# A change to a kernel

A Trainium2 kernel in raw Bass for eight cores. Each change is traced through the code before it is run; then its result is given, and at the end why.

## The inputs

The reference program's inputs, by name, type and shape, before any split over the cores:

~~~text
x: float32 [16, 512, 256]
adj: float32 [16, 512, 512]
nodemask: float32 [16, 512]
L0_gnn_Wq_w: float32 [256, 256]
L0_gnn_Wq_b: float32 [256]
L0_gnn_Wk_w: float32 [256, 256]
L0_gnn_Wk_b: float32 [256]
L0_gnn_Wv_w: float32 [256, 256]
L0_gnn_Wv_b: float32 [256]
L1_gnn_Wqk: float32 [256, 512]
L1_gnn_Wv: float32 [256, 256]
~~~

## The kernel

This version passes the check below.

~~~python
from contextlib import ExitStack
import numpy as np
import concourse.bass as bass
from concourse import mybir
F32 = mybir.dt.float32
F32R = mybir.dt.float32r
ALU = mybir.AluOpType
ACT = mybir.ActivationFunctionType
AX_X = mybir.AxisListType.X
CORES = 8
P = 128
LN_EPS = 1e-5
DMA = 16
class Graph:
    def __init__(self, number):
        self.number = number
    def count(self, per, k):
        return self.number * per + k
def graph_layers_kernel(nc, x, adj, adjT, nodemask, wq_cols, wk, wvT, bv, wqkT, wv1, out):
    B, N, D = x.shape
    T = N // P
    KD = D // P
    VC = D + 2
    C_BK = KD * (D + 1)
    C_MASK = C_BK + KD
    INV_SCALE = 1.0 / float(D) ** 0.5
    WARM_UPS = 19
    assert T == 4 and KD == 2 and B == 2 and wq_cols.shape[1] == C_MASK + B * T
    x_rows = x.rearrange("b (t p) d -> b p t d", p=P)
    adj_rows = adj.rearrange("b (t p) j -> b p t j", p=P)
    adjT_rows = adjT.rearrange("b (t p) i -> b p t i", p=P)
    out_rows = out.rearrange("b (t p) d -> b p t d", p=P)
    first, second = Graph(0), Graph(1)
    with ExitStack() as ctx:
        def sb(name, shape, dt=F32):
            return ctx.enter_context(nc.sbuf_tensor(name, shape, dt))
        def sem(name):
            return ctx.enter_context(nc.semaphore(name))
        def f32(t):
            return t.bitcast(F32)
        ps = ctx.enter_context(nc.psum_tensor("ps", [P, 8, 512], F32))
        BANK_WARM, BANK_BIAS, BANK_BQBK, BANK_M0, BANK_M1 = 5, 4, 0, 6, 1
        BANK_TR = 0
        BANK_SPROJ = (2, 6)
        BANK_S2PROJ = (6, 2)
        BANK_V = (4, 5, 6, 7)
        BANK_S = (2, 3, 4, 5)
        BANK_PV = (0, 1, 2, 3)
        BANK_S2 = ((4, 5, 6, 7), (5, 6, 0, 2))
        BANK_V2 = ((4, 1, 3, 2), (5, 6, 4, 0))
        BANK_SMALL = 7
        m1_psum_rows = ps[:, BANK_M1, :].rearrange("p (k d) -> p k d", k=KD)
        def small(n, col, width):
            at = n.number * 256 + col
            return ps[:, BANK_SMALL, at:at + width]
        MAX_COL, SUM_COL = P, P + 8
        def score_bank(t):
            return ps[:, BANK_S[t]]
        def v2_tile(n, t):
            return ps[:, BANK_V2[n.number][t], 0:D]
        ident, ones, neg_half = sb("ident", [P, P]), sb("ones", [P, P]), sb("neg_half", [P, T])
        wk_sb, wq_sb = sb("wk_sb", [P, KD * D]), sb("wq_sb", [P, C_MASK + B * T])
        wk_rows = wk_sb[:].rearrange("p (k d) -> p k d", k=KD)
        wq_bq = wq_sb[:, 0:C_BK].rearrange("p (k d) -> p k d", k=KD)
        bk_col, mask_col = wq_sb[:, C_BK:C_MASK], wq_sb[:, C_MASK:C_MASK + B * T]
        mask_scaled = sb("mask_scaled", [P, B, T])
        bqbk_1, bqbk_col = sb("bqbk_1", [P, 1]), sb("bqbk_col", [P, 1])
        wvT_sb, wqkT_sb, wv1_sb = sb("wvT_sb", [P, KD, D]), sb("wqkT_sb", [P, 2 * KD, D]), sb("wv1_sb", [P, KD, D])
        bv_all = sb("bv_all", [P, D])
        M0h, M0l = sb("M0h", [P, KD, D], F32R), sb("M0l", [P, KD, D], F32R)
        wqkh, wqkl = sb("wqkh", [P, 2 * KD, D], F32R), sb("wqkl", [P, 2 * KD, D], F32R)
        M1h, M1l = sb("M1h", [P, KD, D], F32R), sb("M1l", [P, KD, D], F32R)
        Wvh, Wvl = sb("Wvh", [P, KD, VC], F32R), sb("Wvl", [P, KD, VC], F32R)
        W1h, W1l = sb("W1h", [P, KD, D], F32R), sb("W1l", [P, KD, D], F32R)
        sbias, bqbk = sb("sbias", [P, KD]), sb("bqbk", [P, 1])
        x_in = [sb(f"x_in{i}", [P, T, D]) for i in range(B)]
        adjT_in = [sb(f"adjT_in{i}", [P, T, N]) for i in range(B)]
        adj_in = [sb(f"adj_in{i}", [P, T, N]) for i in range(B)]
        mask_all = [sb(f"mask_all{i}", [P, N]) for i in range(B)]
        x1 = [sb(f"x1_{i}", [P, T, D]) for i in range(B)]
        hT = [(sb(f"hTh{i}", [P, KD, N], F32R), sb(f"hTl{i}", [P, KD, N], F32R)) for i in range(B)]
        h2T = [(sb("h2Th0", [P, KD, N], F32R), sb("h2Tl0", [P, KD, N], F32R)), hT[0]]
        soft = [sb(f"soft{i}", [P, T]) for i in range(B)]
        xn, xn2 = sb("xn", [P, T, D]), sb("xn2", [P, T, D])
        sTh, sTl = sb("sTh", [P, KD, N], F32R), sb("sTl", [P, KD, N], F32R)
        s2Th, s2Tl = sb("s2Th", [P, KD, N], F32R), sb("s2Tl", [P, KD, N], F32R)
        vh, vl = sb("vh", [P, T, VC], F32R), sb("vl", [P, T, D], F32R)
        e_row = sb("e_row", [P, T])
        Ph, Pl = sb("Ph", [P, T, N], F32R), sb("Pl", [P, T, N], F32R)
        row_inv = sb("row_inv", [P, T])
        st1, st2 = sb("st1", [P, T, 6]), sb("st2", [P, T, 6])
        mom1, mom2 = sb("mom1", [P, 4, T]), sb("mom2", [P, 4, T])
        ve1, ve2 = sb("ve1", [P, T]), sb("ve2", [P, T])
        rstd1, rstd2 = sb("rstd1", [P, T]), sb("rstd2", [P, T])
        mean1 = sb("mean1", [P, T])
        nmr1, nmr2 = sb("nmr1", [P, T]), sb("nmr2", [P, T])
        w_products = sb("w_products", [P, T, N])
        w_log = [sb(f"w_log{i}", [P, T]) for i in range(B)]
        max4, neg_max4, neg_max = sb("max4", [T, 1]), sb("neg_max4", [T, P]), sb("neg_max", [P, 1])
        w_exp, w_sum, w_inv = sb("w_exp", [P, T]), sb("w_sum", [P, 1]), sb("w_inv", [P, 1])
        sv = sb("sv", [P, T, D])
        x_landed = [[sem(f"x_landed0{part}") for part in "ab"], [sem("x_landed1")]]
        adjT_landed = [sem(f"adjT_landed{i}") for i in range(B)]
        adj_landed = [sem(f"adj_landed{i}") for i in range(B)]
        mask_landed = [sem(f"mask_landed{i}") for i in range(B)]
        w0_landed, wqk_landed = sem("w0_landed"), sem("wqk_landed")
        wv_landed, wv1_landed, bv_landed = sem("wv_landed"), sem("wv1_landed"), sem("bv_landed")
        ones_ready, const_ready, v_ones = sem("ones_ready"), sem("const_ready"), sem("v_ones")
        mask_ready, bqbk_ready = sem("mask_ready"), sem("bqbk_ready")
        m0_psum, m0h_ready, m0_ready = sem("m0_psum"), sem("m0h_ready"), sem("m0_ready")
        wvh_ready, wvcol_ready, wv_ready = sem("wvh_ready"), sem("wvcol_ready"), sem("wv_ready")
        bias_psum, bias_ready = sem("bias_psum"), sem("bias_ready")
        wqkh_ready, wqkl_ready = sem("wqkh_ready"), sem("wqkl_ready")
        m1_psum, m1h_ready, m1_ready = sem("m1_psum"), sem("m1h_ready"), sem("m1_ready")
        w1h_ready, w1_ready = sem("w1h_ready"), sem("w1_ready")
        stats1, moments1, var1 = sem("stats1"), sem("moments1"), sem("var1")
        var1_half, rstd1_half = sem("var1_half"), sem("rstd1_half")
        rstd1_ready, nmr1_ready, mean1_ready = sem("rstd1_ready"), sem("nmr1_ready"), sem("mean1_ready")
        xn_by_dve, xn_by_act, xbv_ready = sem("xn_by_dve"), sem("xn_by_act"), sem("xbv_ready")
        hT_psum, hTh_ready, hTl_ready = sem("hT_psum"), sem("hTh_ready"), sem("hTl_ready")
        sT_psum, sTh_ready, sTl_ready = sem("sT_psum"), sem("sTh_ready"), sem("sTl_ready")
        v_psum, vh_ready, vl_ready, e_ready = sem("v_psum"), sem("vh_ready"), sem("vl_ready"), sem("e_ready")
        s_psum, exp_ready, p_ready = sem("s_psum"), sem("exp_ready"), sem("p_ready")
        ph_ready, pl_ready = sem("ph_ready"), sem("pl_ready")
        pv_psum, inv_ready, x1_ready = sem("pv_psum"), sem("inv_ready"), sem("x1_ready")
        stats2, moments2, var2 = sem("stats2"), sem("moments2"), sem("var2")
        rstd2_ready, nmr2_ready = sem("rstd2_ready"), sem("nmr2_ready")
        xn2_by_dve, xn2_by_act = sem("xn2_by_dve"), sem("xn2_by_act")
        h2T_psum, h2Th_ready, h2Tl_ready = sem("h2T_psum"), sem("h2Th_ready"), sem("h2Tl_ready")
        s2T_psum, s2Th_ready, s2Tl_ready = sem("s2T_psum"), sem("s2Th_ready"), sem("s2Tl_ready")
        adjm_ready, s2_psum, w_ready = sem("adjm_ready"), sem("s2_psum"), sem("w_ready")
        wlogT_psum = sem("wlogT_psum")
        max4_ready, negmax4_ready = sem("max4_ready"), sem("negmax4_ready")
        max_psum, negmax_ready, wexp_ready = sem("max_psum"), sem("negmax_ready"), sem("wexp_ready")
        sum_psum, winv_ready, soft_ready = sem("sum_psum"), sem("winv_ready"), sem("soft_ready")
        v2_psum, sv_ready = [sem(f"v2_psum{i}") for i in range(B)], sem("sv_ready")
        y_by_pool, y_by_dve, stored = sem("y_by_pool"), sem("y_by_dve"), sem("stored")
        X_PARTS, HALVES, TILES1 = (slice(0, 2), slice(2, 4)), (1, 0), (2, 3, 0, 1)
        DVE_XN1 = T - 1
        ACT_XN2 = T // 2
        block = ctx.enter_context(nc.Block())
        @block.sync
        def _(sp):
            sp.dma_start(x_in[0][:, X_PARTS[1]], x_rows[0][:, X_PARTS[1]]).then_inc(x_landed[0][1], DMA)
            sp.wait_ge(const_ready, 3)
            sp.dma_start(wq_sb[:], wq_cols).then_inc(w0_landed, DMA)
            sp.wait_ge(x_landed[0][1], DMA)
            sp.dma_start(wvT_sb[:], wvT.rearrange("(k p) d -> p k d", p=P)).then_inc(wv_landed, DMA)
            sp.dma_start(x_in[1][:], x_rows[1]).then_inc(x_landed[1][0], DMA)
            sp.dma_start(wqkT_sb[:], wqkT.rearrange("(k p) d -> p k d", p=P)).then_inc(wqk_landed, DMA)
            sp.dma_start(bv_all[:], bv.rearrange("(a d) -> a d", a=1).to_broadcast([P, D])).then_inc(bv_landed, DMA)
            sp.dma_start(adjT_in[0][:], adjT_rows[0]).then_inc(adjT_landed[0], DMA)
            for i in range(B):
                if i > 0:
                    sp.dma_start(wv1_sb[:], wv1.rearrange("(k p) d -> p k d", p=P)).then_inc(wv1_landed, DMA)
                    sp.dma_start(adjT_in[i][:], adjT_rows[i]).then_inc(adjT_landed[i], DMA)
                sp.dma_start(mask_all[i][:], nodemask[i:i + 1, :].to_broadcast([P, N])).then_inc(mask_landed[i], DMA)
                sp.dma_start(adj_in[i][:], adj_rows[i]).then_inc(adj_landed[i], DMA)
            stores = 0
            def store(n, tiles):
                sp.dma_start(out_rows[n.number, :, tiles], x1[n.number][:, tiles]).then_inc(stored, DMA)
                return stores + 1
            for tiles in slice(0, 2), slice(2, 3), slice(3, 4):
                sp.wait_ge(y_by_pool, tiles.stop)
                stores = store(first, tiles)
            for tiles in slice(0, 2), slice(2, 3), slice(3, 4):
                sp.wait_ge(y_by_dve, tiles.stop)
                stores = store(second, tiles)
            sp.wait_ge(stored, stores * DMA)
        @block.gpsimd
        def _(pool):
            def power(ve, rstd, var_sem, var_done, rstd_sem):
                pool.wait_ge(var_sem, var_done)
                nc.gpsimd.tensor_tensor(rstd[:], ve[:], neg_half[:], ALU.pow).then_inc(rstd_sem, 1)
            def power_half(half, tiles):
                pool.wait_ge(var1_half, half + 1)
                nc.gpsimd.tensor_tensor(rstd1[:, tiles], ve1[:, tiles], neg_half[:, tiles], ALU.pow).then_inc(rstd1_half, 1)
            def add_value_bias(n):
                nc.gpsimd.tensor_tensor(x_in[n.number][:], x_in[n.number][:],
                                        bv_all[:].rearrange("p (o d) -> p o d", o=1).to_broadcast([P, T, D]),
                                        ALU.add).then_inc(xbv_ready, 1)
            def mask_adjacency(n):
                pool.wait_ge(adj_landed[n.number], DMA)
                pool.wait_ge(mask_landed[n.number], DMA)
                for t in range(T):
                    adj_t = adj_in[n.number][:, t]
                    nc.gpsimd.tensor_tensor(adj_t, adj_t, mask_all[n.number][:], ALU.mult).then_inc(adjm_ready, 1)
            def add_residual(n, t):
                pool.wait_ge(sv_ready, t + 1)
                x1_t = x1[n.number][:, t]
                nc.gpsimd.tensor_tensor(x1_t, sv[:, t], x1_t, ALU.add).then_inc(y_by_pool, 1)
            nc.gpsimd.memset(ones[:], 1.0).then_inc(ones_ready, 1)
            nc.gpsimd.memset(ident[:], 0.0).then_inc(const_ready, 1)
            nc.gpsimd.memset(neg_half[:], -0.5).then_inc(const_ready, 1)
            pool.wait_ge(const_ready, 2)
            nc.gpsimd.affine_select(out=ident[:], in_=ident[:], compare_op=ALU.not_equal, fill=1.0, base=0,
                                    pattern=[[-1, P]], channel_multiplier=1).then_inc(const_ready, 1)
            for half, part in enumerate(HALVES):
                power_half(half, X_PARTS[part])
            power(ve1, rstd1, var1, 1, rstd1_ready)
            pool.wait_ge(bv_landed, DMA)
            pool.wait_ge(xn_by_dve, DVE_XN1)
            pool.wait_ge(xn_by_act, T - DVE_XN1)
            pool.wait_ge(wqkl_ready, 1)
            add_value_bias(first)
            pool.wait_ge(xn_by_act, T - DVE_XN1 + T)
            add_value_bias(second)
            power(ve2, rstd2, var2, 1, rstd2_ready)
            pool.wait_ge(xn2_by_dve, T - ACT_XN2)
            mask_adjacency(first)
            mask_adjacency(second)
            power(ve2, rstd2, var2, 2, rstd2_ready)
            for t in range(T):
                add_residual(first, t)
        @block.scalar
        def _(act):
            def normalise1(n, t):
                act.wait_ge(nmr1_ready, n.count(1, 1))
                nc.scalar.activation(xn[:, t], x_in[n.number][:, t], ACT.Identity, bias=nmr1[:, t:t + 1],
                                     scale=rstd1[:, t:t + 1]).then_inc(xn_by_act, 1)
            def normalise2(n):
                act.wait_ge(nmr2_ready, n.count(1, 1))
                for t in range(ACT_XN2):
                    nc.scalar.activation(xn2[:, t], x1[n.number][:, t], ACT.Identity, bias=nmr2[:, t:t + 1],
                                         scale=rstd2[:, t:t + 1]).then_inc(xn2_by_act, 1)
            def hT_high(n, k):
                act.wait_ge(hT_psum, n.count(KD, k + 1))
                nc.scalar.activation(hT[n.number][0][:, k], ps[:, BANK_TR + k], ACT.Relu).then_inc(hTh_ready, 1)
            def sT_high(n, k):
                act.wait_ge(sT_psum, n.count(KD, k + 1))
                nc.scalar.activation(sTh[:, k], ps[:, BANK_SPROJ[n.number] + k], ACT.Identity, bias=sbias[:, k:k + 1]
                                     ).then_inc(sTh_ready, 1)
            def v_high(n, pair):
                act.wait_ge(v_psum, n.count(T, 2 * pair + 2))
                tiles, banks = slice(2 * pair, 2 * pair + 2), slice(BANK_V[2 * pair], BANK_V[2 * pair] + 2)
                nc.scalar.activation(vh[:, tiles, 0:D], ps[:, banks, 0:D], ACT.Identity).then_inc(vh_ready, 1)
            def exp_scores(n, t):
                act.wait_ge(s_psum, n.count(T, t + 1))
                act.wait_ge(e_ready, n.count(2, t // 2 + 1))
                nc.scalar.activation(score_bank(t), score_bank(t), ACT.Exp, bias=e_row[:, t:t + 1]).then_inc(exp_ready, 1)
            def P_high(n, t):
                act.wait_ge(p_ready, n.count(T, t + 1))
                nc.scalar.activation(Ph[:, t], score_bank(t), ACT.Identity).then_inc(ph_ready, 1)
            def h2T_high(n, k):
                act.wait_ge(h2T_psum, n.count(KD, k + 1))
                nc.scalar.activation(h2T[n.number][0][:, k], ps[:, BANK_TR + k], ACT.Relu).then_inc(h2Th_ready, 1)
            def s2T_high(n, k):
                act.wait_ge(s2T_psum, n.count(KD, k + 1))
                nc.scalar.activation(s2Th[:, k], ps[:, BANK_S2PROJ[n.number] + k], ACT.Identity).then_inc(s2Th_ready, 1)
            def exp_w(n):
                act.wait_ge(negmax_ready, n.count(1, 1))
                nc.scalar.activation(w_exp[:], w_log[n.number][:], ACT.Exp, bias=neg_max[:], accum_out=w_sum[:]
                                     ).then_inc(wexp_ready, 1)
            def softmax(n):
                act.wait_ge(winv_ready, n.count(1, 1))
                nc.scalar.activation(soft[n.number][:], w_exp[:], ACT.Copy, scale=w_inv[:]).then_inc(soft_ready, 1)
            def softmax_v(n, t):
                act.wait_ge(soft_ready, n.count(1, 1))
                act.wait_ge(v2_psum[n.number], t + 1)
                nc.scalar.activation(sv[:, t], v2_tile(n, t), ACT.Copy, scale=soft[n.number][:, t:t + 1]
                                     ).then_inc(sv_ready, 1)
            nc.scalar.dma_start(x_in[0][:, X_PARTS[0]], x_rows[0][:, X_PARTS[0]]).then_inc(x_landed[0][0], DMA)
            act.wait_ge(const_ready, 3)
            nc.scalar.dma_start(wk_sb[:], wk).then_inc(w0_landed, DMA)
            normalise1(first, TILES1[3])
            act.wait_ge(m0_psum, 1)
            nc.scalar.activation(M0h[:], ps[:, BANK_M0:BANK_M0 + KD, 0:D], ACT.Identity).then_inc(m0h_ready, 1)
            hT_high(first, 0)
            hT_high(first, 1)
            act.wait_ge(wv_landed, DMA)
            nc.scalar.activation(Wvh[:, :, 0:D], wvT_sb[:], ACT.Identity).then_inc(wvh_ready, 1)
            act.wait_ge(bias_ready, 1)
            sT_high(first, 0)
            sT_high(first, 1)
            act.wait_ge(wqk_landed, DMA)
            nc.scalar.activation(wqkh[:], wqkT_sb[:], ACT.Identity).then_inc(wqkh_ready, 1)
            normalise1(second, 0)
            v_high(first, 0)
            normalise1(second, 1)
            v_high(first, 1)
            normalise1(second, 2)
            normalise1(second, 3)
            exp_scores(first, 0)
            exp_scores(first, 1)
            P_high(first, 0)
            hT_high(second, 0)
            hT_high(second, 1)
            P_high(first, 1)
            exp_scores(first, 2)
            exp_scores(first, 3)
            P_high(first, 2)
            P_high(first, 3)
            act.wait_ge(m1_psum, 1)
            nc.scalar.activation(M1h[:], m1_psum_rows, ACT.Identity).then_inc(m1h_ready, 1)
            sT_high(second, 0)
            sT_high(second, 1)
            nc.scalar.activation(mask_scaled[:].rearrange("p b t -> p (b t)"), mask_col, ACT.Copy,
                                 scale=INV_SCALE).then_inc(mask_ready, 1)
            v_high(second, 0)
            v_high(second, 1)
            normalise2(first)
            exp_scores(second, 0)
            exp_scores(second, 1)
            P_high(second, 0)
            h2T_high(first, 0)
            h2T_high(first, 1)
            exp_scores(second, 2)
            P_high(second, 1)
            exp_scores(second, 3)
            P_high(second, 2)
            P_high(second, 3)
            s2T_high(first, 0)
            s2T_high(first, 1)
            normalise2(second)
            h2T_high(second, 0)
            h2T_high(second, 1)
            s2T_high(second, 0)
            s2T_high(second, 1)
            exp_w(first)
            softmax(first)
            for t in range(T - 1):
                softmax_v(first, t)
            exp_w(second)
            softmax_v(first, T - 1)
            softmax(second)
        @block.vector
        def _(dve):
            def stats(n, t):
                nc.vector.bn_stats(st1[:, t], x_in[n.number][:, t]).then_inc(stats1, 1)
            def variance(st, mom, ve, stats_sem, stats_done, mom_sem, mom_done, var_sem):
                dve.wait_ge(stats_sem, stats_done)
                nc.vector.tensor_tensor(mom[:, 0], st[:, :, 1], st[:, :, 4], ALU.add).then_inc(mom_sem, 1)
                nc.vector.tensor_tensor(mom[:, 1], st[:, :, 1], st[:, :, 4], ALU.subtract).then_inc(mom_sem, 1)
                nc.vector.scalar_tensor_tensor(out=mom[:, 2], in0=st[:, :, 2], scalar=D * LN_EPS, in1=st[:, :, 5],
                                               op0=ALU.add, op1=ALU.add).then_inc(mom_sem, 1)
                dve.wait_ge(mom_sem, mom_done + 2)
                nc.vector.scalar_tensor_tensor(out=mom[:, 3], in0=mom[:, 1], scalar=0.25, in1=mom[:, 1],
                                               op0=ALU.mult, op1=ALU.mult).then_inc(mom_sem, 1)
                dve.wait_ge(mom_sem, mom_done + 4)
                nc.vector.scalar_tensor_tensor(out=ve, in0=mom[:, 2], scalar=1.0 / D, in1=mom[:, 3],
                                               op0=ALU.mult, op1=ALU.add).then_inc(var_sem, 1)
            def variance1_half(half, tiles):
                variance(st1[:, tiles], mom1[:, :, tiles], ve1[:, tiles], stats1, 2 * half + 2, moments1, 4 * half, var1_half)
            def variance1_second():
                variance(st1[:], mom1[:], ve1[:], stats1, 2 * T, moments1, 8, var1)
            def variance2(n):
                variance(st2[:], mom2[:], ve2[:], stats2, n.count(T, T), moments2, 4 * n.number, var2)
            def neg_mean_rstd(mom, rstd, nmr, rstd_sem, rstd_done, nmr_sem):
                dve.wait_ge(rstd_sem, rstd_done)
                nc.vector.scalar_tensor_tensor(out=nmr[:], in0=mom[:, 0], scalar=-0.5, in1=rstd[:],
                                               op0=ALU.mult, op1=ALU.mult).then_inc(nmr_sem, 1)
            def normalise2(n):
                dve.wait_ge(nmr2_ready, n.count(1, 1))
                for t in range(ACT_XN2, T):
                    nc.vector.tensor_scalar(xn2[:, t], x1[n.number][:, t], rstd2[:, t:t + 1], nmr2[:, t:t + 1],
                                            ALU.mult, ALU.add).then_inc(xn2_by_dve, 1)
            def relu_low(high, low, k, high_sem, low_sem, n):
                dve.wait_ge(high_sem, n.count(KD, k + 1))
                nc.vector.scalar_tensor_tensor(out=low[:, k], in0=ps[:, BANK_TR + k], scalar=0.0, in1=f32(high[:, k]),
                                               op0=ALU.max, op1=ALU.subtract).then_inc(low_sem, 1)
            def hT_low(n, k):
                relu_low(*hT[n.number], k, hTh_ready, hTl_ready, n)
            def h2T_low(n, k):
                relu_low(*h2T[n.number], k, h2Th_ready, h2Tl_ready, n)
            def sT_low(n, k):
                dve.wait_ge(sTh_ready, n.count(KD, k + 1))
                nc.vector.scalar_tensor_tensor(out=sTl[:, k], in0=ps[:, BANK_SPROJ[n.number] + k], scalar=sbias[:, k:k + 1],
                                               in1=f32(sTh[:, k]), op0=ALU.add, op1=ALU.subtract
                                               ).then_inc(sTl_ready, 1)
            def s2T_low(n, k):
                dve.wait_ge(s2Th_ready, n.count(KD, k + 1))
                nc.vector.tensor_tensor(s2Tl[:, k], ps[:, BANK_S2PROJ[n.number] + k], f32(s2Th[:, k]), ALU.subtract
                                        ).then_inc(s2Tl_ready, 1)
            def v_low(n, pair):
                tiles, banks = slice(2 * pair, 2 * pair + 2), slice(BANK_V[2 * pair], BANK_V[2 * pair] + 2)
                dve.wait_ge(vh_ready, n.count(2, pair + 1))
                nc.vector.tensor_tensor(vl[:, tiles], ps[:, banks, 0:D], f32(vh[:, tiles, 0:D]), ALU.subtract
                                        ).then_inc(vl_ready, 1)
                nc.vector.tensor_scalar(e_row[:, tiles], ps[:, banks, D], bqbk[:], None, ALU.add).then_inc(e_ready, 1)
            def weigh(n, t):
                dve.wait_ge(exp_ready, n.count(T, t + 1))
                if t == 0:
                    dve.wait_ge(adjT_landed[n.number], DMA)
                nc.vector.tensor_tensor(score_bank(t), score_bank(t), adjT_in[n.number][:, t], ALU.mult).then_inc(p_ready, 1)
            def P_low(n, t):
                dve.wait_ge(ph_ready, n.count(T, t + 1))
                nc.vector.tensor_tensor(Pl[:, t], score_bank(t), f32(Ph[:, t]), ALU.subtract).then_inc(pl_ready, 1)
            def residual(n, t):
                bank = BANK_PV[t]
                dve.wait_ge(pv_psum, n.count(T, t + 1))
                nc.vector.reciprocal(row_inv[:, t:t + 1], ps[:, bank, D:D + 1]).then_inc(inv_ready, 1)
                dve.wait_ge(inv_ready, n.count(T, t + 1))
                dve.wait_ge(xbv_ready, n.count(1, 1))
                nc.vector.scalar_tensor_tensor(out=x1[n.number][:, t], in0=ps[:, bank, 0:D],
                                               scalar=row_inv[:, t:t + 1], in1=x_in[n.number][:, t],
                                               op0=ALU.mult, op1=ALU.add).then_inc(x1_ready, 1)
                dve.wait_ge(x1_ready, n.count(T, t + 1))
                nc.vector.bn_stats(st2[:, t], x1[n.number][:, t]).then_inc(stats2, 1)
            def row_score(n, t):
                dve.wait_ge(s2_psum, n.count(T, t + 1))
                dve.wait_ge(adjm_ready, n.count(T, t + 1))
                dve.wait_ge(mask_ready, 1)
                nc.vector.tensor_tensor_reduce(out=w_products[:, t], in0=ps[:, BANK_S2[n.number][t]],
                                               in1=adj_in[n.number][:, t], scale=mask_scaled[:, n.number, t:t + 1], scalar=0.0,
                                               op0=ALU.mult, op1=ALU.add, accum_out=w_log[n.number][:, t:t + 1]
                                               ).then_inc(w_ready, 1)
            def tile_maxima(n):
                dve.wait_ge(wlogT_psum, n.count(1, 1))
                nc.vector.tensor_reduce(max4[:], small(n, 0, P)[0:T], AX_X, ALU.max).then_inc(max4_ready, 1)
                dve.wait_ge(max4_ready, n.count(1, 1))
                nc.vector.tensor_scalar(neg_max4[:], small(n, 0, P)[0:T], max4[:], -1.0, ALU.max, ALU.mult
                                        ).then_inc(negmax4_ready, 1)
            def maximum(n):
                dve.wait_ge(max_psum, n.count(1, 1))
                nc.vector.tensor_reduce(neg_max[:], small(n, MAX_COL, T), AX_X, ALU.min).then_inc(negmax_ready, 1)
            def inverse_sum(n):
                dve.wait_ge(sum_psum, n.count(1, 1))
                nc.vector.reciprocal(w_inv[:], small(n, SUM_COL, 1)).then_inc(winv_ready, 1)
            nc.vector.memset(Wvl[:, :, D:VC].bitcast(F32), 0.0)
            nc.vector.memset(Wvh[:, :, D:VC].bitcast(F32), 0.0)
            nc.vector.memset(vh[:, :, D + 1:VC].bitcast(F32), 0.0)
            nc.vector.memset(vh[:, :, D:D + 1].bitcast(F32), 1.0).then_inc(v_ones, 1)
            def normalise_first(t):
                nc.vector.tensor_scalar(xn[:, t], x_in[0][:, t], mean1[:, t:t + 1], rstd1[:, t:t + 1],
                                        ALU.subtract, ALU.mult).then_inc(xn_by_dve, 1)
            for half, part in enumerate(HALVES):
                tiles = X_PARTS[part]
                dve.wait_ge(x_landed[0][part], DMA)
                for t in range(tiles.start, tiles.stop):
                    stats(first, t)
                variance1_half(half, tiles)
                nc.vector.tensor_scalar(mean1[:, tiles], mom1[:, 0, tiles], 0.5, None, ALU.mult).then_inc(mean1_ready, 1)
            dve.wait_ge(rstd1_half, 1)
            dve.wait_ge(mean1_ready, 2)
            normalise_first(TILES1[0])
            normalise_first(TILES1[1])
            dve.wait_ge(rstd1_half, 2)
            nc.vector.scalar_tensor_tensor(out=nmr1[:, TILES1[3]:TILES1[3] + 1], in0=mom1[:, 0, TILES1[3]:TILES1[3] + 1],
                                           scalar=-0.5, in1=rstd1[:, TILES1[3]:TILES1[3] + 1],
                                           op0=ALU.mult, op1=ALU.mult).then_inc(nmr1_ready, 1)
            normalise_first(TILES1[2])
            dve.wait_ge(m0h_ready, 1)
            nc.vector.tensor_tensor(M0l[:], ps[:, BANK_M0:BANK_M0 + KD, 0:D], f32(M0h[:]), ALU.subtract
                                    ).then_inc(m0_ready, 1)
            hT_low(first, 0)
            hT_low(first, 1)
            dve.wait_ge(w0_landed, 2 * DMA)
            nc.vector.tensor_tensor(bqbk_1[:], bk_col[:, 1:2], wq_bq[:, 1, D:D + 1], ALU.mult).then_inc(bqbk_ready, 1)
            dve.wait_ge(m0_psum, 1)
            nc.vector.tensor_copy(Wvh[:, :, D], ps[:, BANK_M0:BANK_M0 + KD, D]).then_inc(wvcol_ready, 1)
            dve.wait_ge(bqbk_ready, 1)
            nc.vector.scalar_tensor_tensor(out=bqbk_col[:], in0=wq_bq[:, 0, D:D + 1], scalar=bk_col[:, 0:1],
                                           in1=bqbk_1[:], op0=ALU.mult, op1=ALU.add).then_inc(bqbk_ready, 1)
            dve.wait_ge(wvcol_ready, 1)
            nc.vector.tensor_tensor(Wvl[:, :, D], ps[:, BANK_M0:BANK_M0 + KD, D], f32(Wvh[:, :, D]), ALU.subtract
                                    ).then_inc(wv_ready, 1)
            dve.wait_ge(bias_psum, 1)
            nc.vector.tensor_copy(sbias[:], ps[:, BANK_BIAS, 0:KD]).then_inc(bias_ready, 1)
            dve.wait_ge(wvh_ready, 1)
            nc.vector.tensor_tensor(Wvl[:, :, 0:D], wvT_sb[:], f32(Wvh[:, :, 0:D]), ALU.subtract).then_inc(wv_ready, 1)
            dve.wait_ge(x_landed[1][0], DMA)
            stats(second, 0)
            stats(second, 1)
            stats(second, 2)
            stats(second, 3)
            dve.wait_ge(bias_psum, 2)
            nc.vector.tensor_copy(bqbk[:], ps[:, BANK_BQBK, 0:1]).then_inc(bias_ready, 1)
            variance1_second()
            sT_low(first, 0)
            neg_mean_rstd(mom1, rstd1, nmr1, rstd1_ready, 1, nmr1_ready)
            sT_low(first, 1)
            dve.wait_ge(wqkh_ready, 1)
            nc.vector.tensor_tensor(wqkl[:], wqkT_sb[:], f32(wqkh[:]), ALU.subtract).then_inc(wqkl_ready, 1)
            v_low(first, 0)
            v_low(first, 1)
            weigh(first, 0)
            weigh(first, 1)
            P_low(first, 0)
            hT_low(second, 0)
            hT_low(second, 1)
            P_low(first, 1)
            weigh(first, 2)
            weigh(first, 3)
            P_low(first, 2)
            P_low(first, 3)
            dve.wait_ge(m1h_ready, 1)
            nc.vector.tensor_tensor(M1l[:], m1_psum_rows, f32(M1h[:]), ALU.subtract).then_inc(m1_ready, 1)
            sT_low(second, 0)
            sT_low(second, 1)
            for t in range(T):
                residual(first, t)
            variance2(first)
            dve.wait_ge(wv1_landed, DMA)
            nc.vector.tensor_copy(W1h[:], wv1_sb[:]).then_inc(w1h_ready, 1)
            v_low(second, 0)
            neg_mean_rstd(mom2, rstd2, nmr2, rstd2_ready, 1, nmr2_ready)
            normalise2(first)
            v_low(second, 1)
            weigh(second, 0)
            weigh(second, 1)
            P_low(second, 0)
            h2T_low(first, 0)
            h2T_low(first, 1)
            weigh(second, 2)
            P_low(second, 1)
            weigh(second, 3)
            P_low(second, 2)
            P_low(second, 3)
            s2T_low(first, 0)
            s2T_low(first, 1)
            for t in range(T):
                residual(second, t)
            variance2(second)
            dve.wait_ge(w1h_ready, 1)
            nc.vector.tensor_tensor(W1l[:], wv1_sb[:], f32(W1h[:]), ALU.subtract).then_inc(w1_ready, 1)
            row_score(first, 0)
            neg_mean_rstd(mom2, rstd2, nmr2, rstd2_ready, 2, nmr2_ready)
            normalise2(second)
            row_score(first, 1)
            row_score(first, 2)
            row_score(first, 3)
            h2T_low(second, 0)
            h2T_low(second, 1)
            tile_maxima(first)
            s2T_low(second, 0)
            maximum(first)
            s2T_low(second, 1)
            inverse_sum(first)
            for t in range(T):
                row_score(second, t)
            tile_maxima(second)
            maximum(second)
            inverse_sum(second)
            dve.wait_ge(soft_ready, second.count(1, 1))
            for t in range(T):
                dve.wait_ge(v2_psum[second.number], t + 1)
                x1_t = x1[second.number][:, t]
                nc.vector.scalar_tensor_tensor(out=x1_t, in0=v2_tile(second, t), scalar=soft[second.number][:, t:t + 1],
                                               in1=x1_t, op0=ALU.mult, op1=ALU.add).then_inc(y_by_dve, 1)
        @block.tensor
        def _(pe):
            HIGH, LOW = 0, 1
            def accumulate(out_ap, pairs, begins=True, ends=True):
                for i, (stationary, moving) in enumerate(pairs):
                    mm = nc.tensor.matmul(out_ap, stationary, moving, start=begins and i == 0,
                                          stop=ends and i == len(pairs) - 1)
                return mm
            def transposed(src, done):
                for k in range(KD):
                    for t in range(T):
                        mm = nc.tensor.transpose(ps[:, BANK_TR + k, t * P:(t + 1) * P], src[:, t, k * P:(k + 1) * P],
                                                 ident[:])
                    mm.then_inc(done, 1)
            def transpose_first_h():
                for i, t in enumerate(TILES1):
                    if i < DVE_XN1:
                        pe.wait_ge(xn_by_dve, i + 1)
                    else:
                        pe.wait_ge(xn_by_act, i + 1 - DVE_XN1)
                    for k in range(KD):
                        mm = nc.tensor.transpose(ps[:, BANK_TR + k, t * P:(t + 1) * P], xn[:, t, k * P:(k + 1) * P],
                                                 ident[:])
                        if i == T - 1:
                            mm.then_inc(hT_psum, 1)
            def transpose_second_h():
                pe.wait_ge(xn_by_act, T - DVE_XN1 + T)
                transposed(xn, hT_psum)
            def transpose_h2(n):
                pe.wait_ge(xn2_by_act, n.count(ACT_XN2, ACT_XN2))
                pe.wait_ge(xn2_by_dve, n.count(T - ACT_XN2, T - ACT_XN2))
                transposed(xn2, h2T_psum)
            def project(n, weight, h, bank, high_sem, low_sem, done):
                (wh, wl), (hh, hl) = weight, h
                def high(k, q, **ends):
                    cols = slice(k * P, (k + 1) * P)
                    accumulate(ps[:, bank + k], [(wh[:, q, cols], hh[:, q]), (wl[:, q, cols], hh[:, q])],
                               begins=q == 0, ends=False)
                def low(k):
                    cols = slice(k * P, (k + 1) * P)
                    accumulate(ps[:, bank + k], [(wh[:, q, cols], hl[:, q]) for q in range(KD)], begins=False
                               ).then_inc(done, 1)
                pe.wait_ge(high_sem, n.count(KD, 1))
                for k in range(KD):
                    high(k, 0)
                pe.wait_ge(high_sem, n.count(KD, 2))
                for k in range(KD):
                    high(k, 1)
                pe.wait_ge(low_sem, n.count(KD, 2))
                for k in range(KD):
                    low(k)
            def values(n, t):
                rows_t = slice(t * P, (t + 1) * P)
                hh, hl = hT[n.number]
                accumulate(ps[:, BANK_V[t], 0:VC],
                           [pair for q in range(KD) for pair in ((hh[:, q, rows_t], Wvh[:, q]),
                                                                 (hh[:, q, rows_t], Wvl[:, q]),
                                                                 (hl[:, q, rows_t], Wvh[:, q]))]).then_inc(v_psum, 1)
            def scores(n, t):
                if t == 0:
                    pe.wait_ge(sTl_ready, n.count(KD, KD))
                if t == 2:
                    pe.wait_ge(e_ready, n.count(2, 1))
                rows_t = slice(t * P, (t + 1) * P)
                hh, hl = hT[n.number]
                accumulate(ps[:, BANK_S[t]],
                           [pair for q in range(KD) for pair in ((sTh[:, q, rows_t], hh[:, q]),
                                                                 (sTh[:, q, rows_t], hl[:, q]),
                                                                 (sTl[:, q, rows_t], hh[:, q]))]).then_inc(s_psum, 1)
            def weighted_values(n, t):
                rows_t = slice(t * P, (t + 1) * P)
                bank = ps[:, BANK_PV[t], 0:VC]
                if t == 0:
                    pe.wait_ge(vl_ready, n.count(2, 2))
                for j in range(T):
                    if t == 0:
                        pe.wait_ge(ph_ready, n.count(T, j + 1))
                    accumulate(bank, [(Ph[:, j, rows_t], vh[:, j])], begins=j == 0, ends=False)
                    accumulate(bank[:, 0:D], [(Ph[:, j, rows_t], vl[:, j])], begins=False, ends=False)
                for j in range(T):
                    if t == 0:
                        pe.wait_ge(pl_ready, n.count(T, j + 1))
                    mm = accumulate(bank, [(Pl[:, j, rows_t], vh[:, j])], begins=False, ends=j == T - 1)
                mm.then_inc(pv_psum, 1)
            def scores2(n, tiles):
                hh, hl = h2T[n.number]
                waits = tiles[0] == 0
                for q in range(KD):
                    if waits:
                        pe.wait_ge(s2Th_ready, n.count(KD, q + 1))
                    for t in tiles:
                        rows_t = slice(t * P, (t + 1) * P)
                        accumulate(ps[:, BANK_S2[n.number][t]], [(hh[:, q, rows_t], s2Th[:, q]), (hl[:, q, rows_t], s2Th[:, q])],
                                   begins=q == 0, ends=False)
                    if waits:
                        pe.wait_ge(s2Tl_ready, n.count(KD, q + 1))
                    for t in tiles:
                        rows_t = slice(t * P, (t + 1) * P)
                        mm = accumulate(ps[:, BANK_S2[n.number][t]], [(hh[:, q, rows_t], s2Tl[:, q])],
                                        begins=False, ends=q == KD - 1)
                        if q == KD - 1:
                            mm.then_inc(s2_psum, 1)
            def values2(n, t):
                rows_t = slice(t * P, (t + 1) * P)
                hh, hl = h2T[n.number]
                accumulate(v2_tile(n, t),
                           [pair for q in range(KD) for pair in ((hh[:, q, rows_t], W1h[:, q]),
                                                                 (hh[:, q, rows_t], W1l[:, q]),
                                                                 (hl[:, q, rows_t], W1h[:, q]))]).then_inc(v2_psum[n.number], 1)
            def values2_beside(n, t, between):
                rows_t = slice(t * P, (t + 1) * P)
                hh, hl = h2T[n.number]
                for q in range(KD):
                    mm = accumulate(v2_tile(n, t), [(hh[:, q, rows_t], W1h[:, q]), (hh[:, q, rows_t], W1l[:, q]),
                                                    (hl[:, q, rows_t], W1h[:, q])], begins=q == 0, ends=q == KD - 1)
                    if q == 0:
                        between()
                mm.then_inc(v2_psum[n.number], 1)
            def log_weights_transposed(n):
                pe.wait_ge(w_ready, n.count(T, T))
                nc.tensor.transpose(small(n, 0, P)[0:T], w_log[n.number][:], ident[:]).then_inc(wlogT_psum, 1)
            def maxima_to_all(n):
                pe.wait_ge(negmax4_ready, n.count(1, 1))
                nc.tensor.transpose(small(n, MAX_COL, T), neg_max4[:], ident[0:T, 0:T]).then_inc(max_psum, 1)
            def sum_to_all(n):
                pe.wait_ge(wexp_ready, n.count(1, 1))
                nc.tensor.matmul(small(n, SUM_COL, 1), ones[:], w_sum[:], start=True, stop=True).then_inc(sum_psum, 1)
            def warm_up(times):
                for _ in range(times):
                    nc.tensor.matmul(ps[:, BANK_WARM, 0:P], ones[:], ones[:], start=True, stop=True)
            pe.wait_ge(ones_ready, 1)
            warm_up(WARM_UPS)
            pe.wait_ge(w0_landed, 2 * DMA)
            for k in range(KD):
                mm = accumulate(ps[:, BANK_M0 + k, 0:D + 1],
                                [(wk_rows[:, q, k * P:(k + 1) * P], wq_bq[:, q]) for q in range(KD)])
            mm.then_inc(m0_psum, 1)
            pe.wait_ge(const_ready, 3)
            transpose_first_h()
            def score_bias():
                for k in range(KD):
                    mm = accumulate(ps[:, BANK_BIAS, k:k + 1],
                                    [(wq_bq[:, q, k * P:(k + 1) * P], bk_col[:, q:q + 1]) for q in range(KD)])
                mm.then_inc(bias_psum, 1)
            def project_s(n):
                project(n, (M0h, M0l), hT[n.number], BANK_SPROJ[n.number], hTh_ready, hTl_ready, sT_psum)
            def project_s2(n):
                project(n, (M1h, M1l), h2T[n.number], BANK_S2PROJ[n.number], h2Th_ready, h2Tl_ready, s2T_psum)
            score_bias()
            pe.wait_ge(m0_ready, 1)
            project_s(first)
            pe.wait_ge(bqbk_ready, 2)
            nc.tensor.matmul(ps[:, BANK_BQBK, 0:1], ones[:], bqbk_col[:], start=True, stop=True
                             ).then_inc(bias_psum, 1)
            pe.wait_ge(wv_ready, 2)
            pe.wait_ge(bias_ready, 1)
            values(first, 0)
            values(first, 1)
            values(first, 2)
            values(first, 3)
            scores(first, 0)
            scores(first, 1)
            pe.wait_ge(bias_ready, 2)
            transpose_second_h()
            scores(first, 2)
            scores(first, 3)
            pe.wait_ge(e_ready, 2)
            project_s(second)
            pe.wait_ge(wqkl_ready, 1)
            for k in range(KD):
                cols = slice(k * P, (k + 1) * P)
                mm = accumulate(m1_psum_rows[:, k],
                                [pair for q in range(KD) for pair in ((wqkh[:, KD + q, cols], wqkh[:, q]),
                                                                      (wqkh[:, KD + q, cols], wqkl[:, q]),
                                                                      (wqkl[:, KD + q, cols], wqkh[:, q]))])
            mm.then_inc(m1_psum, 1)
            pe.wait_ge(v_ones, 1)
            weighted_values(first, 0)
            pe.wait_ge(m1_ready, 1)
            for t in range(1, T):
                weighted_values(first, t)
            pe.wait_ge(sTl_ready, second.count(KD, KD))
            for t in range(T):
                values(second, t)
            pe.wait_ge(x1_ready, first.count(T, T))
            scores(second, 0)
            scores(second, 1)
            transpose_h2(first)
            scores(second, 2)
            scores(second, 3)
            pe.wait_ge(e_ready, second.count(2, 2))
            project_s2(first)
            for t in range(T):
                weighted_values(second, t)
            for t in range(T):
                scores2(first, (t,))
            transpose_h2(second)
            pe.wait_ge(w1_ready, 1)
            pe.wait_ge(w_ready, first.count(T, 1))
            values2(first, 0)
            log_weights_transposed(first)
            project_s2(second)
            maxima_to_all(first)
            scores2(second, (0, 1))
            sum_to_all(first)
            scores2(second, (2,))
            scores2(second, (3,))
            values2(first, 1)
            values2_beside(first, 2, lambda: log_weights_transposed(second))
            values2(first, 3)
            maxima_to_all(second)
            values2(second, 0)
            sum_to_all(second)
            values2(second, 1)
            pe.wait_ge(sv_ready, 1)
            values2(second, 2)
            values2(second, 3)
def kernel(x, adj, nodemask, L0_gnn_Wq_w, L0_gnn_Wq_b, L0_gnn_Wk_w, L0_gnn_Wk_b, L0_gnn_Wv_w, L0_gnn_Wv_b,
           L1_gnn_Wqk, L1_gnn_Wv):
    import concourse.bacc as bacc
    from concourse.bass_utils import run_bass_kernel_spmd
    def by_partition(a):
        return np.swapaxes(np.reshape(a, (-1, P, a.shape[-1])), 0, 1)
    graphs = x.shape[0] // CORES
    wq_bq = np.concatenate([by_partition(L0_gnn_Wq_w), by_partition(L0_gnn_Wq_b[:, None])], axis=2)
    bk = by_partition(L0_gnn_Wk_b[:, None])
    shared = {
        "wk": np.reshape(by_partition(L0_gnn_Wk_w), (P, -1)), "wvT": np.transpose(L0_gnn_Wv_w), "bv": L0_gnn_Wv_b,
        "wqkT": np.transpose(L1_gnn_Wqk), "wv1": L1_gnn_Wv,
    }
    in_maps = []
    for c in range(CORES):
        mine = slice(c * graphs, (c + 1) * graphs)
        mask = by_partition(np.reshape(nodemask[mine], (-1, 1)))
        wq_cols = np.concatenate([np.reshape(a, (P, -1)) for a in (wq_bq, bk, mask)], axis=1)
        own = {"x": x[mine], "adj": adj[mine], "adjT": np.transpose(adj[mine], (0, 2, 1)), "nodemask": nodemask[mine],
               "wq_cols": wq_cols}
        in_maps.append({name: np.ascontiguousarray(a) for name, a in {**own, **shared}.items()})
    nc = bacc.Bacc("TRN2", target_bir_lowering=False, num_devices=1)
    ins = [nc.dram_tensor(name, a.shape, F32, kind="ExternalInput").ap() for name, a in in_maps[0].items()]
    out = nc.dram_tensor("out", in_maps[0]["x"].shape, F32, kind="ExternalOutput").ap()
    graph_layers_kernel(nc, *ins, out)
    result = run_bass_kernel_spmd(nc, in_maps, core_ids=list(range(CORES)))
    return np.concatenate([r["out"] for r in result.results], axis=0)
~~~

## The check

Each version is built for the chip and then run in the instruction-level simulator with its race detector on. The run must end, and the outputs must be finite and agree with the reference within bounds. A version can fail by a data race, a semaphore race, a deadlock, NaN or inf, wrong values, a read of memory that it has not written, or a refusal by the build. The simulator fills memory that was never written with NaN and refuses most reads of bytes that still belong to an earlier tile.

## Change 1, to the kernel above

~~~diff
--- before.py
+++ after.py
@@ -45,7 +45,7 @@
         BANK_S2PROJ = (6, 2)
         BANK_V = (4, 5, 6, 7)
         BANK_S = (2, 3, 4, 5)
-        BANK_PV = (0, 1, 2, 3)
+        BANK_PV = (0, 2, 3, 1)
         BANK_S2 = ((4, 5, 6, 7), (5, 6, 0, 2))
         BANK_V2 = ((4, 1, 3, 2), (5, 6, 4, 0))
         BANK_SMALL = 7
@@ -569,7 +569,7 @@
                 pe.wait_ge(xn2_by_act, n.count(ACT_XN2, ACT_XN2))
                 pe.wait_ge(xn2_by_dve, n.count(T - ACT_XN2, T - ACT_XN2))
                 transposed(xn2, h2T_psum)
-            def project(n, weight, h, bank, high_sem, low_sem, done):
+            def project(n, weight, h, bank, high_sem, low_sem, done, by_block):
                 (wh, wl), (hh, hl) = weight, h
                 def high(k, q, **ends):
                     cols = slice(k * P, (k + 1) * P)
@@ -579,6 +579,15 @@
                     cols = slice(k * P, (k + 1) * P)
                     accumulate(ps[:, bank + k], [(wh[:, q, cols], hl[:, q]) for q in range(KD)], begins=False
                                ).then_inc(done, 1)
+                if by_block:
+                    pe.wait_ge(high_sem, n.count(KD, 2))
+                    for k in range(KD):
+                        high(k, 0)
+                        high(k, 1)
+                        if k == 0:
+                            pe.wait_ge(low_sem, n.count(KD, 2))
+                        low(k)
+                    return
                 pe.wait_ge(high_sem, n.count(KD, 1))
                 for k in range(KD):
                     high(k, 0)
@@ -596,31 +605,51 @@
                                                                  (hh[:, q, rows_t], Wvl[:, q]),
                                                                  (hl[:, q, rows_t], Wvh[:, q]))]).then_inc(v_psum, 1)
             def scores(n, t):
+                rows_t = slice(t * P, (t + 1) * P)
+                hh, hl = hT[n.number]
                 if t == 0:
+                    pe.wait_ge(sTh_ready, n.count(KD, KD))
+                    pe.wait_ge(sTl_ready, n.count(KD, 1))
+                    accumulate(ps[:, BANK_S[t]], [(sTh[:, q, rows_t], h[:, q]) for q in range(KD) for h in (hh, hl)],
+                               ends=False)
                     pe.wait_ge(sTl_ready, n.count(KD, KD))
+                    accumulate(ps[:, BANK_S[t]], [(sTl[:, q, rows_t], hh[:, q]) for q in range(KD)], begins=False
+                               ).then_inc(s_psum, 1)
+                    return
                 if t == 2:
                     pe.wait_ge(e_ready, n.count(2, 1))
-                rows_t = slice(t * P, (t + 1) * P)
-                hh, hl = hT[n.number]
                 accumulate(ps[:, BANK_S[t]],
                            [pair for q in range(KD) for pair in ((sTh[:, q, rows_t], hh[:, q]),
                                                                  (sTh[:, q, rows_t], hl[:, q]),
                                                                  (sTl[:, q, rows_t], hh[:, q]))]).then_inc(s_psum, 1)
-            def weighted_values(n, t):
+            def high_rows(n, t):
                 rows_t = slice(t * P, (t + 1) * P)
                 bank = ps[:, BANK_PV[t], 0:VC]
-                if t == 0:
-                    pe.wait_ge(vl_ready, n.count(2, 2))
                 for j in range(T):
                     if t == 0:
                         pe.wait_ge(ph_ready, n.count(T, j + 1))
                     accumulate(bank, [(Ph[:, j, rows_t], vh[:, j])], begins=j == 0, ends=False)
                     accumulate(bank[:, 0:D], [(Ph[:, j, rows_t], vl[:, j])], begins=False, ends=False)
+            def low_rows(n, t):
+                rows_t = slice(t * P, (t + 1) * P)
+                bank = ps[:, BANK_PV[t], 0:VC]
                 for j in range(T):
                     if t == 0:
                         pe.wait_ge(pl_ready, n.count(T, j + 1))
                     mm = accumulate(bank, [(Pl[:, j, rows_t], vh[:, j])], begins=False, ends=j == T - 1)
                 mm.then_inc(pv_psum, 1)
+            def weighted_values(n, last_bank_sem):
+                pe.wait_ge(vl_ready, n.count(2, 2))
+                high_rows(n, 0)
+                pe.wait_ge(pl_ready, n.count(T, 1))
+                high_rows(n, 1)
+                low_rows(n, 0)
+                low_rows(n, 1)
+                high_rows(n, 2)
+                low_rows(n, 2)
+                pe.wait_ge(last_bank_sem, 1)
+                high_rows(n, 3)
+                low_rows(n, 3)
             def scores2(n, tiles):
                 hh, hl = h2T[n.number]
                 waits = tiles[0] == 0
@@ -682,9 +711,11 @@
                                     [(wq_bq[:, q, k * P:(k + 1) * P], bk_col[:, q:q + 1]) for q in range(KD)])
                 mm.then_inc(bias_psum, 1)
             def project_s(n):
-                project(n, (M0h, M0l), hT[n.number], BANK_SPROJ[n.number], hTh_ready, hTl_ready, sT_psum)
+                project(n, (M0h, M0l), hT[n.number], BANK_SPROJ[n.number], hTh_ready, hTl_ready, sT_psum,
+                        n is second)
             def project_s2(n):
-                project(n, (M1h, M1l), h2T[n.number], BANK_S2PROJ[n.number], h2Th_ready, h2Tl_ready, s2T_psum)
+                project(n, (M1h, M1l), h2T[n.number], BANK_S2PROJ[n.number], h2Th_ready, h2Tl_ready, s2T_psum,
+                        True)
             score_bias()
             pe.wait_ge(m0_ready, 1)
             project_s(first)
@@ -714,13 +745,12 @@
                                                                       (wqkl[:, KD + q, cols], wqkh[:, q]))])
             mm.then_inc(m1_psum, 1)
             pe.wait_ge(v_ones, 1)
-            weighted_values(first, 0)
-            pe.wait_ge(m1_ready, 1)
-            for t in range(1, T):
-                weighted_values(first, t)
+            weighted_values(first, m1_ready)
+            values(second, 0)
+            values(second, 1)
             pe.wait_ge(sTl_ready, second.count(KD, KD))
-            for t in range(T):
-                values(second, t)
+            values(second, 2)
+            values(second, 3)
             pe.wait_ge(x1_ready, first.count(T, T))
             scores(second, 0)
             scores(second, 1)
@@ -729,8 +759,7 @@
             scores(second, 3)
             pe.wait_ge(e_ready, second.count(2, 2))
             project_s2(first)
-            for t in range(T):
-                weighted_values(second, t)
+            weighted_values(second, m1_ready)
             for t in range(T):
                 scores2(first, (t,))
             transpose_h2(second)
~~~

### Trace

1. The diff, hunk by hunk.
- `BANK_PV` becomes (0, 2, 3, 1), so tiles 1, 2 and 3 move to banks 2, 3 and 1.
- `project` gains `by_block`: it waits on both high counts, then does high(0,0), high(0,1), a low wait, low(0), high(1,0), high(1,1), low(1).
- `scores` for t == 0 is split: `sTh_ready` full, `sTl_ready` one, four matmuls, `sTl_ready` full, two matmuls.
- `weighted_values` is split into `high_rows` and `low_rows`, with a new order and a `pl_ready` wait.
- `project_s` uses the block form only for second. `project_s2` always uses it.
- PE body: values(second, 0) and values(second, 1) move ahead of the `sTl_ready` wait. Both graphs pass `m1_ready`.

2. `scores(first, 0)` writes bank 2, which is also `BANK_SPROJ[0]`. Could it overwrite a projection still being read? Bank 2 is read by `sT_high(first, 0)` (`sTh_ready` 1) and `sT_low(first, 0)` (`sTl_ready` 1). The new waits are `sTh_ready` >= 2 and `sTl_ready` >= 1, so both reads have completed. `sT_low(first, 1)` may still run, but it reads bank 3, a different bank. Both sTh halves are written, and hh and hl were waited for in `project`. sTl is read only after `sTl_ready` >= 2, and that also frees bank 3 for scores(first, 1).

3. The accumulation flags there: the first matmul has start, the next three do not, and the last two run with `begins=False` and stop on the last. There are six products, the same set as before in another order. `s_psum` rises once, then `return`. The rounding change is of fp32 summation order only.

4. For second, scores(second, 0) comes after `x1_ready` >= 4, so every residual read of banks 0, 2, 3, 1 has finished. `sTh_ready` 4 and `sTl_ready` 3 then 4 are already met by the earlier `sTl_ready` wait for 4.

5. `project_s(second)` writes banks 6 and 7 after `e_ready` >= 2. The e_row operation is the last reader of first's V banks 6 and 7. It waits `hTh_ready` >= 4, then `hTl_ready` >= 4 before low(0). Does any producer of those need PE work placed later? `hT_high(second, k)` needs `hT_psum` 3 and 4, from transposes issued before. On ACT the preceding P_high(first, 0) needs weigh(first, 0), from scores(first, 0). P_low(first, 0) on DVE likewise. No cycle. Low products follow both highs in each bank, with start only at q == 0. `sT_psum` reaches 3 after bank 6 and 4 after bank 7, so ACT reads bank 6 while PE writes bank 7, which the PSUM rule of the Trainium skill permits because the banks differ.

6. The M1 product goes to bank 1. Second's transposed h in bank 1 was read before `hTl_ready` 4, already waited for.

7. weighted_values(first). `vl_ready` >= 2, then high_rows(0) on bank 0: its last content was second's transposed h, released by `hTl_ready` 4. Waits `ph_ready` 1, 2, 3, 4 follow. Then `pl_ready` >= 1 and high_rows(1) on bank 2. Who still uses bank 2? exp_scores(0), weigh(0), P_high(0) and P_low(0); the last two are covered by `ph_ready` 4 and `pl_ready` 1. P_low(1) to P_low(3) read banks 3, 4 and 5, not 2. Is Ph complete? `ph_ready` 4 was met in high_rows(0).

8. low_rows(0) waits `pl_ready` 1 to 4, so low_rows(1) needs no wait, and bank 3 is free for high_rows(2). Bank 1 for tile 3 sits behind `m1_ready` >= 1, issued by the M1l subtraction after `M1h`. Both readers of M1 in PSUM are thus done. Two groups are open together, in banks 0 and 2; start clears bits only in its own bank, so neither disturbs the other. In each group the column range 0:D with vl is inside the 0:VC range already begun.

9. `pv_psum` rises in the order low(0), low(1), low(2), low(3), giving 1 to 4, matching `residual`, which waits t+1 and reads `BANK_PV[t]`. Could `m1_ready` deadlock? ACT reaches M1h after P_high(first, 3), DVE reaches M1l after P_low(first, 3) and before residual, and `m1_psum` was issued earlier on PE. Nothing there waits for `pv_psum`.

10. The moved values(second, 0) and (1) write banks 4 and 5, last read by P_low(first, 2) and (3): `pl_ready` 4, `ph_ready` 4. Their inputs hT[1] and Wv were waited for. The removed cover, `sTl_ready`, protects banks 6 and 7 and still precedes tiles 2 and 3. v_high(second, 0) waits `v_psum` 6 and overwrites vh; values(second, 1) follows every weighted_values(first) matmul, and TensorE matmuls complete in program order, so the vh and vl reads are over.

11. transpose_h2(first) writes banks 0 and 1, PV tiles 0 and 3 of first: `x1_ready` 4 covers both. scores(second, 2) on bank 4 waits `e_ready` 3, and that operation reads banks 4 and 5 last.

12. project_s2(first) uses banks 6 and 7 after `e_ready` 4. Its full high wait needs h2T_high(first), preceded on ACT by P_high(second, 0), fed by scores(second, 0), already issued. h2T_low follows P_low(second, 0). No later PE work is needed.

13. weighted_values(second): bank 0 is free after `h2Tl_ready` 2; `ph_ready` 5 to 8; `pl_ready` >= 5 means P_low(second, 0) left bank 2; `pl_ready` 8 frees bank 3; bank 1 is free by the same `h2Tl_ready` 2. The `m1_ready` wait is already met and does nothing, so is bank 1 unprotected? The project_s2 low wait closes it.

14. transpose_h2(second) writes banks 0 and 1 where PV tile 3, the last residual, now sits in bank 1. There is no direct `x1_ready` wait. It waits `xn2_by_act` 4 and `xn2_by_dve` 4, which need `nmr2_ready` 2, `rstd2_ready` 2, `var2` 2, and variance2 waits `stats2` >= 8. The eighth bn_stats follows an `x1_ready` 8 wait, so the bank 1 read is complete.

15. project_s2(second) writes banks 2 and 3, PV tiles 1 and 2: covered by the same chain. Its early full wait needs h2T_low(second, 1), which stands before tile_maxima(first) on DVE and after row_score(first, 3), fed by scores2(first). No cycle. scores2 on bank 2 still follows `s2Tl_ready` 4, and values2 banks keep their waits.

16. Names and operands: `second` exists in the closure, every `project` call passes eight arguments, `mm` is bound in `low_rows`, and `rows_t` is set before the t == 0 branch. No shapes or dtypes change. The new waits watch semaphores raised by one engine each, in order.

17. No fault was found. The riskiest new access is high_rows(1) writing bank 2 while P_low still runs on other banks; `pe.wait_ge(pl_ready, n.count(T, 1))` closes it. Next is the bank 1 reuse by transpose_h2(second), closed through `stats2`. The forecast is a pass.

Verdict before the run: it passes the check (chance of passing: 95 in 100).

### Result

The version passed the check. It also gave the right result on a Trainium2 chip.

## Why change 1 passed

A near version failed with a data race:

~~~text
PsumBankConflict: PSUM bank conflict (core 0): DVE READ(ps) and the earlier PE WRITE(ps) both use PSUM bank 2, partitions 0-31, and nothing orders them: the earlier instruction is PE instruction #76 and engine DVE is only synchronized with PE instructions through #48.
Prior Instruction I-643 :  PE Matmult out=[dt.float32@ps_set+1024:[[4096, 128], [1, 512]]] in=[dt.float32r@hTl0_set+512:[[1024, 128], [1, 512]], dt.float32r@sTh_set+512:[[1024, 128], [1, 128]]] start_tensor_calc=False stop_tensor_calc=False tile_size=(128, 128) tile_position=(0, 0) 
[cut]
~~~

From that version to this one:

~~~diff
--- before.py
+++ after.py
@@ -610,4 +610,5 @@
                 if t == 0:
                     pe.wait_ge(sTh_ready, n.count(KD, KD))
+                    pe.wait_ge(sTl_ready, n.count(KD, 1))
                     accumulate(ps[:, BANK_S[t]], [(sTh[:, q, rows_t], h[:, q]) for q in range(KD) for h in (hh, hl)],
                                ends=False)
~~~

`scores(first, 0)` now starts its sTh products before `sTl` is complete. Its output is bank 2 (`BANK_S[0]`), which is also `BANK_SPROJ[0]`. ScalarE reads bank 2 in `sT_high(first, 0)`, and VectorE reads it in `sT_low(first, 0)`. `pe.wait_ge(sTh_ready, n.count(KD, KD))` covers only the ScalarE reads. `pe.wait_ge(sTl_ready, n.count(KD, 1))` holds TensorE until the VectorE read of bank 2 has completed. `sT_low(first, 1)` may still run, but it reads bank 3. The wait for `n.count(KD, KD)` then precedes both the sTl products and `scores(first, 1)` on bank 3.

The near version lacks only the `sTl_ready` wait for 1. Its message names a PE write and a DVE read of bank 2. The printed matmul has `hTl0_set+512` and `sTh_set+512`, so it is the fourth early product (q = 1, `hl`) of tile 0. Counting PE matmuls and transposes from the first warm-up, that product is #76 and the `bqbk_col` matmul is #48. The DVE instruction itself is cut from the message, but VectorE has then passed its `bias_psum` wait for 2 and not yet `v_low(first, 0)`, and its only read of bank 2 between those is `sT_low(first, 0)`.

The deciding rule is on the PSUM page: two engines on one bank and quadrant at once collide, reads included. The message applies it. In the kernel before change 1, a full `sTl_ready` wait before the first product gave the protection. The version also gave the right result on a chip; the near version on a chip is not run.

The trace in hindsight. The forecast was right. Step 2 decided it: it names both readers of bank 2 and closes the VectorE one with `sTl_ready` >= 1, the very wait that the near version lacks.

Step 5 is false where it says "so ACT reads bank 6 while PE writes bank 7". Before `sT_high(second, 0)`, ScalarE runs M1h behind `act.wait_ge(m1_psum, 1)`, and that increment comes after all of `project_s(second)`. The overlap cannot happen.

Step 15 is loose where it says "Its early full wait needs h2T_low(second, 1)". That holds for the full low wait, which now stands before the bank 3 high parts but after the two bank 2 high parts. The full high wait, which comes first, needs `h2T_high(second, 1)`.

Neither touches the verdict. The pass shows no race reported for the reordered banks. No step rested on unprinted lines.

To carry over. When part of a PSUM accumulation is moved ahead of a wait on an operand it does not read, check whether that wait also kept another engine's read of the output bank apart, and that a remaining wait covers each such reader.
